# A change to a kernel

A Trainium2 kernel in raw Bass. Each change is traced through the code before it is run; then its result is given, and at the end why.

## The inputs

From the reference program:

~~~python
kernel_name = 'mk_xattn_ffn_d1_seqx_r8_d9cb2f'
~~~

The reference program's inputs, by name, type and shape:

~~~text
x: float32 [16, 128, 256]
ctx_2048: float32 [16, 128, 256]
mask_BxS2_ff1: float32 [16, 128]
L0_xattn_Wq: float32 [256, 256]
L0_xattn_bq: float32 [256]
L0_xattn_Wk: float32 [256, 256]
L0_xattn_bk: float32 [256]
L0_xattn_Wv: float32 [256, 256]
L0_xattn_bv: float32 [256]
L0_xattn_Wqf: float32 [64, 16]
L0_xattn_Wkf: float32 [64, 16]
L0_xattn_Wo: float32 [256, 256]
L0_xattn_bo: float32 [256]
L0_ffn_gate_w: float32 [256, 8]
L0_ffn_w1: float32 [8, 256, 896]
L0_ffn_w2: float32 [8, 896, 256]
L0_ffn_w3: float32 [8, 256, 896]
~~~

## The kernel

This version passes the check below. Parts that the changes do not touch are left out, as marked.

~~~python
from contextlib import ExitStack
import concourse.bass as bass
from concourse import mybir
P = 128
T, D = 2048, 256
NT = T // P
NPR = NT // 2
KD = D // P
NH, HD, FD = 16, 16, 64
HALF = NH * FD // KD
QUART = HALF // 2
PAIRS = NH // 2
AUG = HD + 1
E, M = 8, 896
MB = M // P
MC = M // 2
ROW = D + 2
CAP = T + P
PAD_AT = E * CAP
CUT = (0, 2, 6, 12, NT)
EARLY = ((0, 0, 5), (1, 0, 5), (1, P, 5), (0, P, 6))
AHEAD = len(EARLY)
LIMITS = {5: (P, 2 * P), 6: (2 * P, 2 * P)}
SURE = 2 * T // P
MOST = SURE + E + AHEAD
TILES = MOST + 2
W13, W2 = KD * M, MB * D
WALL = 2 * W13 + W2
PIECE = 896
PIECES = WALL // PIECE
# ... lines 31 to 39 left out
def build(nc, x, ctxT, maskT, wqT, bq, wkT, bk, wvT, bv, bdq, bdk, woT, bo, gate, w1, w2, w3, out):
    bucket = nc.dram_tensor("bucket", [PAD_AT + P, ROW], F32, kind="Internal").ap()
    with ExitStack() as stack:
        def sb(name, shape, dt=F32):
            return stack.enter_context(nc.sbuf_tensor(name, shape, dt))
        def sem(name):
            return stack.enter_context(nc.semaphore(name))
# ... lines 47 to 53 stand in the diff
        ones = sb("ones", [P, P], BF16)
        before = sb("before", [P, P], BF16)
        expert_no = sb("expert_no", [P, E])
# ... lines 57 to 59 left out
        next_free, short = sb("next_free", [P, E]), sb("short", [P, E])
        minus_half = sb("minus_half", [P, NT])
        pad_rows = sb("pad_rows", [P, ROW])
# ... lines 63 to 93 stand in the diff
        silu_first = sb("silu_first", [P, 1])
        prob = sb("prob", [P, 2, E])
        best, best_i, best_f = sb("best", [P, 2, 8]), sb("best_i", [P, 2, 8], U32), sb("best_f", [P, 2, 2])
# ... lines 97 to 105 left out
        tab_count = sb("tab_count", [1, E], I32)
# ... lines 107 to 113 left out
        tab_row, tab_expert, tab_first, tab_active = (
# ... lines 115 to 117 left out
        g_hi = halves[:, 0:M].rearrange("p (k n) -> p k n", n=P)
        g_lo = halves[:, M:2 * M].rearrange("p (k n) -> p k n", n=P)
        y = qf[:, 4:8, :]
        x_in = x_all[:, 0:4 * ROW].rearrange("p (u d) -> p u d", u=4)
# ... lines 122 to 128 left out
        wk_halves, wv_halves, wo_halves, bdk_halves, bdq_halves = (
            sem(n) for n in ("wk_halves", "wv_halves", "wo_halves", "bdk_halves", "bdq_halves"))
        c_hi_ready, c_lo_ready = sem("c_hi_ready"), sem("c_lo_ready")
        raw_loaded, hi_ready, expert_ready = sem("raw_loaded"), sem("hi_ready"), sem("expert_ready")
# ... lines 133 to 145 left out
        x2T_done, x2T_ready, logits_done = sem("x2T_done"), sem("x2T_ready"), sem("logits_done")
# ... lines 147 to 152 left out
        pad_stored, pads_first = [sem(f"pad_stored{i}") for i in range(3)], sem("pads_first")
        gate_pass = sem("gate_pass")
        x_in_loaded = [sem(f"x_in_loaded{i}") for i in range(4)]
        xT_done, x_hi_ready, x_lo_ready = sem("xT_done"), sem("x_hi_ready"), sem("x_lo_ready")
        h_done, silu_ready, g_ready = sem("h_done"), sem("silu_ready"), sem("g_ready")
        gT_done, g_hi_ready, g_lo_ready = sem("gT_done"), sem("g_hi_ready"), sem("g_lo_ready")
        y_done, y_ready, y_added = sem("y_done"), sem("y_ready"), sem("y_added")
        def settle(eng):
            eng.sem_inc(gate_pass, 1)
        def tiles_of_mixture(eng, step):
            for t in range(AHEAD, 8):
# ... lines 164 to 167 left out
            with eng.Fori(SURE // 4, MOST // 4) as r:
                def tile_if_used(i):
                    go = eng.value_load(tab_active[0:1, bass.ds(4 * r + i, 1)], min_val=0, max_val=1)
# ... lines 171 to 175 left out
        def last_tile(eng, drain):
            n = tiles_used(eng)
            for v in range(4):
                with eng.If(eng.value_load(tab_last[0:1, v:v + 1], min_val=0, max_val=1)):
# ... lines 180 to 183 left out
        def tiles_used(eng):
            return eng.value_load(tab_used[0:1, 0:1], min_val=0, max_val=MOST - SURE) + SURE
        def early(t):
            return isinstance(t, int) and t < AHEAD
        def rows_bank(t):
            return bank[4 if isinstance(t, int) and t < 2 else 7]
        def g_banks(t):
            return ((bank[4], 0, 4), (bank[6 if early(t) else 5], 4, MB))
        def out_bank(i):
            return bank[7 if i == NPR - 1 else 2]
        def weight_rows(e):
            return (
                (0, W13, w1[e].rearrange("(k p) m -> p k m", p=P), M),
                (W13, W13, w3[e].rearrange("(k p) m -> p k m", p=P), M),
                (2 * W13, W2, w2[e].rearrange("(k p) m -> p k m", p=P), D),
# ... lines 199 to 209 left out
        def _(sp):
            def load_x(i):
                a, b = CUT[i], CUT[i + 1]
# ... lines 213 to 220 stand in the diff
            def load_early(t):
                e, row, pairs = EARLY[t]
                for odd in range(2):
                    sp.wait_ge(scattered[odd], 64 * ((pairs + 1 - odd) // 2))
                sp.dma_start(x_in[:, t, :], bucket[e * CAP + row:e * CAP + row + P, :]).then_inc(x_in_loaded[t], 16)
            sp.dma_start(c_in[:], context(0)).then_inc(c_loaded, 16)
# ... lines 227 to 230 left out
            sp.dma_start(wq_s[:], wqT.rearrange("(k p) n -> p k n", p=P)).then_inc(wq_loaded, 16)
# ... lines 232 to 234 left out
            sp.dma_start(c_in[:], context(1)).then_inc(c_loaded, 16)
            sp.dma_start(wo_s, woT.rearrange("(k p) n -> p k n", p=P)).then_inc(wo_loaded, 16)
            sp.dma_start(bo_s[:], bo.to_broadcast([P, D])).then_inc(out_w_loaded, 16)
# ... lines 238 to 241 left out
            for e, row, _ in EARLY:
                sp.dma_start(bucket[e * CAP + row:e * CAP + row + P, :], pad_rows[:]).then_inc(pads_first, 16)
            sp.dma_start(out[T:T + P, :], pad_rows[:, 0:D]).then_inc(x2_stored[0], 16)
            sp.dma_start(bucket[PAD_AT:PAD_AT + P, :], pad_rows[:]).then_inc(pad_stored[1], 16)
# ... lines 246 to 249 left out
            sp.wait_ge(wo_halves, 2)
            load_expert(0)
            for i in range(NPR):
                if i >= 2:
                    store_x2(i - 2)
                if i == 5:
                    sp.wait_ge(expert_ready, 1)
                    load_expert(1)
                if i + 2 < NPR:
                    sp.wait_ge(c_lo_ready, i + 2)
                    sp.dma_start(c_in[:], context(i + 2)).then_inc(c_loaded, 16)
# ... lines 261 to 263 left out
            sp.wait_ge(expert_ready, 2)
            load_expert(2)
# ... lines 266 to 289 stand in the diff
            def inverse_root(r, var, half, step_sem, done):
                pool.tensor_scalar(r[0], var, EPS, None, ALU.add).then_inc(step_sem, 1)
                pool.wait_ge(step_sem, done + 1)
                pool.tensor_tensor(r[1], r[0], half, ALU.pow).then_inc(step_sem, 1)
                pool.wait_ge(step_sem, done + 2)
                pool.tensor_tensor(r[2], r[1], r[1], ALU.mult).then_inc(step_sem, 1)
                pool.wait_ge(step_sem, done + 3)
                pool.tensor_tensor(r[3], r[2], r[0], ALU.mult).then_inc(step_sem, 1)
                pool.wait_ge(step_sem, done + 4)
                pool.tensor_scalar(r[2], r[3], -0.5, 1.5, ALU.mult, ALU.add).then_inc(step_sem, 1)
                pool.wait_ge(step_sem, done + 5)
                pool.tensor_tensor(r[4], r[1], r[2], ALU.mult).then_inc(step_sem, 1)
            def inverse_roots_x(c):
                a, b = CUT[c], CUT[c + 1]
                pool.wait_ge(mv_ready, b)
                inverse_root([rs1[:, i, a:b] for i in range(5)], mv[:, a:b, 1], minus_half[:, a:b], rs1_step, 6 * c)
# ... lines 306 to 308 left out
            def low_context(i):
                pool.wait_ge(c_hi_ready, i + 1)
                pool.tensor_tensor(c_lo[:], c_in[:], c_hi[:].bitcast(F32), ALU.subtract).then_inc(c_lo_ready, 1)
            def add_out_bias(i):
# ... lines 313 to 316 left out
                pool.tensor_tensor(both, both, bo_s[:].rearrange("p (n d) -> p n d", n=1).to_broadcast([P, 2, D]),
# ... lines 318 to 323 left out
            def scatter(i):
                if i == 0:
                    pool.wait_ge(pads_first, 16 * AHEAD)
# ... lines 327 to 330 left out
                for o in range(2):
                    for k in range(2):
                        pool.indirect_dma_start(out=bucket, out_offset=bass.IndirectOffsetOnAxis(ap=slot[:, o, k:k + 1], axis=0),
                                                in_=rows[i % 2][:, o, k, :], in_offset=None).then_inc(scattered[i % 2], 16)
            def low_piece(e, j):
                pool.wait_ge(hi_ready, PIECES * e + j + 1)
                at = (e % 2) * WALL + j * PIECE
                last = pool.tensor_tensor(w_lo[:, at:at + PIECE], raw[:, j * PIECE:(j + 1) * PIECE],
                                          w_hi[:, at:at + PIECE].bitcast(F32), ALU.subtract)
                if j == PIECES - 1:
                    last.then_inc(expert_ready, 1)
            pool.memset(pad_rows[:], 0.0).then_inc(zeroed, 1)
# ... lines 343 to 350 left out
            pool.memset(v_aug[:], 1.0)
            pool.memset(kv[:], 0.0)
            pool.iota(pad_rows[:, D:D + 1].bitcast(U32), pattern=[[0, 1]], base=T, channel_multiplier=1).then_inc(consts_ready, 1)
            low_context(0)
            inverse_roots_x(0)
# ... lines 356 to 358 left out
            pool.iota(expert_base[:], pattern=[[CAP, E]], base=0, channel_multiplier=0, allow_small_or_imprecise_dtypes=True)
            pool.iota(steps[:], pattern=[[0, E], [P, NT]], base=0, channel_multiplier=0, allow_small_or_imprecise_dtypes=True)
            for i in LIMITS:
                pool.memset(limit[i][:, 2:E], 0.0)
                for e in range(2):
                    pool.memset(limit[i][:, e:e + 1], float(e * CAP + LIMITS[i][e]))
            pool.memset(cap_step[:, 0:1], float(CAP))
            pool.memset(cap_step[:, 1:2], float(CAP - 2 * P))
            pool.memset(cap_step[:, 2:E], float(CAP))
            pool.iota(tile_no[:], pattern=[[1, TILES]], base=-AHEAD, channel_multiplier=0,
                      allow_small_or_imprecise_dtypes=True).then_inc(consts_ready, 1)
            inverse_roots_x(1)
            low_context(1)
            add_out_bias(0)
# ... lines 373 to 382 stand in the diff
                    token_numbers(i - 2)
                if i + 1 < NPR:
# ... lines 385 to 387 left out
                    low_piece(0, 2 * i - 4)
                    low_piece(0, 2 * i - 3)
# ... lines 390 to 397 stand in the diff
                if tile_live(t, -1):
                    pool.wait_ge(y_added, 16 * t)
                if not isinstance(t, int):
                    settle(pool)
                pool.indirect_dma_start(out=out, out_offset=bass.IndirectOffsetOnAxis(ap=x_in[:, v, D:D + 1].bitcast(U32), axis=0),
                                        in_=y[:, v, :], in_offset=None, compute_op=ALU.add).then_inc(y_added, 16)
            def mix(t, u):
                if not tile_live(t, -1):
                    return
                first = pool.value_load(tab_first[0:1, bass.ds(t, 1)], min_val=0, max_val=1)
                def low_halves(parts):
                    with pool.If(first):
                        e = pool.value_load(tab_expert[0:1, bass.ds(t, 1)], min_val=1, max_val=E - 2)
                        at = pool.snap(((e + 1) % 2) * WALL)
                        for i in parts:
                            pool.wait_ge(hi_ready, PIECES * e + (PIECES + 2 * i + 2))
                            last = low_part(at, i)
                        if i == 2:
                            last.then_inc(expert_ready, 1)
# ... lines 417 to 435 left out
            pool.wait_ge(y_added, 16 * n)
        @block.tensor
        def _(pe):
# ... lines 439 to 443 left out
            def project_keys(i):
                pe.wait_ge(c_lo_ready, i + 1)
                if i == 0:
                    pe.wait_ge(wk_halves, 2)
                else:
                    pe.wait_ge(xnT_ready, i + 1)
                for h in range(KD):
                    for k in range(KD):
                        last = halves_product(bank[4][:, h * 2 * P:(h + 1) * 2 * P],
                                              (wk_hi[:, k, h * P:(h + 1) * P], wk_lo[:, k, h * P:(h + 1) * P]),
                                              (c_hi[:, k, :], c_lo[:, k, :]), k == 0, k == KD - 1)
                last.then_inc(k_done, 1)
            def project_queries(i):
# ... lines 457 to 461 left out
                for h in range(KD):
                    for k in range(KD):
                        last = nc.tensor.matmul(bank[5][:, h * 2 * P:(h + 1) * 2 * P], wq_s[:, k, h * P:(h + 1) * P],
                                                xnT[:, k, :], start=(k == 0), stop=(k == KD - 1))
                last.then_inc(q_done, 1)
            def key_features(i):
# ... lines 468 to 474 left out
                for o in range(2):
                    for h in range(KD):
                        for part in range(3):
                            for g in range(2):
                                at = slice(64 * g, 64 * g + 64)
                                last = nc.tensor.matmul(bank[2 * o + g][:, h * 2 * P:(h + 1) * 2 * P],
                                                        (kT_lo if part == 1 else kT_hi)[at, h, o * P:(o + 1) * P],
                                                        (bdk_lo if part == 2 else bdk_hi)[at, :],
# ... lines 483 to 485 left out
            def query_features(i):
                pe.wait_ge(qT_lo_ready, i + 1)
                pe.wait_ge(kf_ready, 4 * (i + 1))
                if i == 0:
                    pe.wait_ge(bdq_halves, 2)
                for h in range(KD):
                    for part in range(3):
                        for r in range(4):
                            at = slice(32 * r, 32 * r + 32)
                            last = nc.tensor.matmul(bank[r][:, h * 2 * P:(h + 1) * 2 * P],
                                                    (bdq_lo if part == 2 else bdq_hi)[at, :],
                                                    (qT_lo if part == 1 else qT_hi)[at, h, :],
                                                    start=(part == 0), stop=(part == 2))
                            if h == KD - 1 and part == 2:
                                last.then_inc(qf_done, 1)
            def project_values(i):
                pe.wait_ge(kT_lo_ready, i + 1)
                if i == 0:
                    pe.wait_ge(wv_halves, 2)
                for o in range(2):
                    for k in range(KD):
                        last = halves_product(bank[4][:, o * D:(o + 1) * D],
                                              (c_hi[:, k, o * P:(o + 1) * P], c_lo[:, k, o * P:(o + 1) * P]),
                                              (wv_hi[:, k, :], wv_lo[:, k, :]), k == 0, k == KD - 1)
                last.then_inc(v_done, 1)
            def transpose_x(i):
                pe.wait_ge(xn_ready, i + 1)
                if i > 0:
                    pe.wait_ge(v_ready, i)
                b = bank[7] if i == 0 else bank[4]
                for o in range(2):
                    for k in range(KD):
                        at = k * 2 * P + o * P
                        last = nc.tensor.transpose(b[:, at:at + P], xn[:, o, k * P:(k + 1) * P], ident[:])
                last.then_inc(tr_done, 1)
            def transpose_x2(i):
# ... lines 522 to 526 left out
                for o in range(2):
                    for k in range(KD):
                        at = k * 2 * P + o * P
                        last = nc.tensor.transpose(bank[5][:, at:at + P], rows[i % 2][:, o, 0, k * P:(k + 1) * P], ident[:])
                last.then_inc(x2T_done, 1)
            def gather(i, o):
# ... lines 533 to 540 left out
                for j in range(PAIRS):
                    for half in range(2):
                        last = nc.tensor.matmul(bank[6 + o][half * FD:(half + 1) * FD, j * AUG:(j + 1) * AUG],
                                                kf[:, o, (2 * j + half) * FD:(2 * j + half + 1) * FD],
                                                v_m[:, o, 2 * j + half, :], start=True, stop=True)
                last.then_inc(kv_done, 1)
            def read(i, o):
                pe.wait_ge(kv_ready, 2 * i + o + 1)
                pe.wait_ge(qf_ready, 4 * (i + 1))
                for j in range(PAIRS):
                    last = nc.tensor.matmul(bank[6 + o][:, j * 2 * AUG:(j + 1) * 2 * AUG], qf[:, j, o * P:(o + 1) * P],
                                            kv[:, o, j, :], start=True, stop=True)
                if o == 1:
                    last.then_inc(qkv_done, 1)
            def logits(i):
# ... lines 556 to 558 left out
                for o in range(2):
                    for k in range(KD):
                        for half in range(2):
                            at = o * P + half * (P // 2)
                            last = nc.tensor.matmul(bank[5][half * (P // 2):(half + 1) * (P // 2), o * E:(o + 1) * E],
                                                    x2T[:, k, at:at + P // 2], gate_s[:, k, :],
                                                    start=(k == 0), stop=(k == KD - 1))
                last.then_inc(logits_done, 1)
            def transpose_attention(i):
                pe.wait_ge(att_ready, i + 1)
                for o in range(2):
                    for k in range(KD):
                        at = k * 2 * P + o * P
                        last = nc.tensor.transpose(bank[7][:, at:at + P],
                                                   att[:, o].rearrange("p h d -> p (h d)")[:, k * P:(k + 1) * P], ident[:])
                last.then_inc(attT_done, 1)
            def project_attention(i):
                pe.wait_ge(attT_lo_ready, i + 1)
                if i == 0:
                    pe.wait_ge(wo_halves, 2)
                if i + 1 < NPR:
                    pe.wait_ge(qf_ready, 4 * (i + 1) + 1)
                for o in range(2):
                    for k in range(KD):
                        last = halves_product(out_bank(i)[:, o * D:(o + 1) * D],
                                              (attT_hi[:, k, o * P:(o + 1) * P], attT_lo[:, k, o * P:(o + 1) * P]),
                                              (wo_hi[:, k, :], wo_lo[:, k, :]), k == 0, k == KD - 1)
                last.then_inc(proj_done, 1)
            def rank(i):
                pe.wait_ge(chosen_ready, i + 1)
                pe.wait_ge(exp_ready, i + 1)
                if i >= 1:
                    pe.wait_ge(counted_step, 2 * i)
                so_far = counted[i % 2]
                nc.tensor.matmul(bank[5][:, 0:E], before[:], chosen[:, 0, :], start=True, stop=False)
                nc.tensor.matmul(bank[5][:, 0:E], ones[:], so_far[:], start=False, stop=True)
                nc.tensor.matmul(bank[5][:, E:2 * E], before[:], chosen[:, 1, :], start=True, stop=False)
                nc.tensor.matmul(bank[5][:, E:2 * E], ones[:], chosen[:, 0, :], start=False, stop=False)
                last = nc.tensor.matmul(bank[5][:, E:2 * E], ones[:], so_far[:], start=False, stop=True)
                if i in LIMITS:
                    last = nc.tensor.matmul(bank[5][:, 2 * E:3 * E], ones[:], so_far[:], start=True, stop=True)
                if i == NPR - 1:
                    nc.tensor.matmul(bank[5][:, 2 * E:3 * E], ones[:], so_far[:], start=True, stop=False)
                    nc.tensor.matmul(bank[5][:, 2 * E:3 * E], ones[:], chosen[:, 0, :], start=False, stop=False)
                    last = nc.tensor.matmul(bank[5][:, 2 * E:3 * E], ones[:], chosen[:, 1, :], start=False, stop=True)
                last.then_inc(rank_done, 1)
            pe.wait_ge(consts_ready, 1)
# ... lines 606 to 620 stand in the diff
                    transpose_x(i + 1)
                key_features(i)
                read(i - 1, 1)
                if i >= 2:
                    transpose_x2(i - 2)
                query_features(i)
                if i >= 2:
                    logits(i - 2)
                transpose_attention(i - 1)
                if i + 1 < NPR:
                    project_keys(i + 1)
# ... lines 632 to 639 stand in the diff
                    pe.wait_ge(v_ready, NPR)
                if isinstance(t, int) and t == 2:
                    pe.wait_ge(x2_ready, NPR)
                for k in range(KD):
                    last = nc.tensor.transpose(rows_bank(t)[:, k * P:(k + 1) * P], x_in[:, u, k * P:(k + 1) * P], ident[:])
                last.then_inc(xT_done, 1)
            def slot_at(t):
                if early(t):
                    return EARLY[t][0], EARLY[t][0] % 2 * WALL
                e = pe.value_load(tab_expert[0:1, bass.ds(t, 1)], min_val=0, max_val=E - 1)
                return e, pe.snap((e % 2) * WALL)
            def hidden(t, c):
                e, at = slot_at(t)
                if c == 0:
                    pe.wait_ge(x_lo_ready, t + 1)
                    pe.wait_ge(expert_ready, e + 1)
                if isinstance(t, int) and t == 0 and c == 0:
                    pe.wait_ge(x2_ready, NPR - 1)
                for k in range(KD):
                    for part, stationary in enumerate((x_hi, x_lo)):
                        for b, of in ((c, 0), (2 + c, W13)):
                            for w in ((w_hi, w_lo) if part == 0 else (w_hi,)):
                                last = nc.tensor.matmul(bank[b][:, 0:MC], stationary[:, k, :],
                                                        w[:, bass.ds(at + (of + k * M + c * MC), MC)],
                                                        start=(k == 0 and part == 0 and w is w_hi),
                                                        stop=(k == KD - 1 and part == 1))
# ... lines 666 to 675 stand in the diff
                                                    w[:, bass.ds(at + (2 * W13 + k * D), D)],
                                                    start=(k == 0 and part == 0 and w is w_hi),
                                                    stop=(k == MB - 1 and part == 1))
                last.then_inc(y_done, 1)
            def g_transposes(t):
                for i, (b, first, end) in enumerate(g_banks(t)):
                    if early(t):
# ... lines 683 to 686 left out
                    for k in range(first, end):
                        if k in (0, MC // P):
                            pe.wait_ge(g_ready, 2 * t + (1 if k == 0 else 2))
                        at = (k - first) * P
                        last = nc.tensor.transpose(b[:, at:at + P], g[:, k * P:(k + 1) * P], ident[:])
                    last.then_inc(gT_done, 1)
            def mix(t, u):
                for c in range(2):
                    hidden(t, c)
                x_transposes(t + 1, (u + 1) % 4)
# ... lines 697 to 704 stand in the diff
            transpose_x2(NPR - 2)
            x_transposes(1, 1)
# ... lines 707 to 712 left out
            rank(NPR - 2)
# ... lines 714 to 720 left out
            rank(NPR - 1)
# ... lines 722 to 734 left out
        def _(act):
            def high_weights(loaded, n, hi, of, ready):
                act.wait_ge(loaded, n)
                nc.scalar.copy(hi, of).then_inc(ready, 1)
            def high_context(i):
                act.wait_ge(c_loaded, 16 * (i + 1))
                if i > 0:
                    act.wait_ge(v_done, i)
                nc.scalar.copy(c_hi[:], c_in[:]).then_inc(c_hi_ready, 1)
            def add_bias(b, dst, bias, done, ready, i):
                act.wait_ge(done, i + 1)
# ... lines 746 to 749 left out
            def masked_values(i):
                act.wait_ge(v_ready, i + 1)
                if i > 0:
                    act.wait_ge(kv_done, 2 * i)
                for o in range(2):
                    s = 2 * i + o
                    nc.scalar.activation(v_m[:, o].rearrange("p h c -> p (h c)"), v_aug[:, o].rearrange("p h c -> p (h c)"),
                                         ACT.Copy, scale=mask_s[:, s:s + 1]).then_inc(v_m_ready, 1)
# ... lines 758 to 762 left out
            def query_features(i, r):
                act.wait_ge(qf_done, 4 * i + 4)
                nc.scalar.activation(qf[:].rearrange("p (h r) n -> p r h n", r=4)[:, r],
                                     bank[r][:].rearrange("p (h n) -> p h n", h=KD), ACT.Relu).then_inc(qf_ready, 1)
            def evacuate_transposes(i):
                act.wait_ge(tr_done, i + 1)
                b = bank[7] if i == 0 else bank[4]
                nc.scalar.copy(flat(xnT), b[:]).then_inc(xnT_ready, 1)
            def evacuate_x2(i):
                act.wait_ge(x2T_done, i + 1)
                nc.scalar.copy(flat(x2T), bank[5][:]).then_inc(x2T_ready, 1)
# ... lines 774 to 779 left out
            def high_attention(i):
                act.wait_ge(attT_done, i + 1)
                nc.scalar.copy(flat(attT_hi), bank[7][:]).then_inc(attT_ready, 1)
            def evacuate_kv(i, o):
                act.wait_ge(kv_done, 2 * i + o + 1)
                for half in range(2):
                    lo = half * FD
                    last = nc.scalar.copy(kv[lo:lo + FD, o, :, half * AUG:(half + 1) * AUG],
                                          bank[6 + o][lo:lo + FD, 0:PAIRS * AUG].rearrange("p (j c) -> p j c", c=AUG))
                last.then_inc(kv_ready, 1)
            def high_piece(e, j):
                act.wait_ge(raw_loaded, 48 * (e + 1))
                at = (e % 2) * WALL + j * PIECE
                nc.scalar.copy(w_hi[:, at:at + PIECE], raw[:, j * PIECE:(j + 1) * PIECE]).then_inc(hi_ready, 1)
# ... lines 794 to 798 left out
            high_context(0)
            act.dma_start(bv_s[:], bv.to_broadcast([P, D])).then_inc(v_bias_loaded, 16)
            for dst, src in ((bq_s, bq), (mask_s, maskT)):
                act.dma_start(dst[:], src).then_inc(q_bias_loaded, 16)
            high_weights(wv_loaded, 16, wv_hi, wv_s, wv_halves)
            act.wait_ge(k_bias_loaded, 16)
            add_bias(4, kT_hi, bk_s, k_done, kT_ready, 0)
# ... lines 806 to 819 stand in the diff
            for i in range(1, NPR):
                if 2 <= i <= 4:
# ... lines 822 to 826 left out
                if i + 1 < NPR:
                    high_context(i + 1)
                masked_values(i)
                add_bias(5, qT_hi, bq_s, q_done, qT_ready, i)
                if i + 1 < NPR:
                    evacuate_transposes(i + 1)
# ... lines 833 to 836 left out
                query_features(i, 2)
# ... lines 838 to 842 left out
                for r in (0, 1, 3):
                    query_features(i, r)
                for o in range(2):
                    evacuate_kv(i, o)
            def load(t, u):
                at = act.value_load(tab_row[0:1, bass.ds(t, 1)], min_val=0, max_val=PAD_AT)
                if tile_live(t, -4):
                    act.wait_ge(y_added, 16 * (t - 3))
                act.dma_start(x_in[:, u, :], bucket[bass.ds(at, P), :]).then_inc(x_in_loaded[u], 16)
            def evacuate_x(t):
                act.wait_ge(xT_done, t + 1)
                nc.scalar.copy(x_hi.rearrange("p k n -> p (k n)"), rows_bank(t)[:, 0:D]).then_inc(x_hi_ready, 1)
            def evacuate_y(t, v):
                act.wait_ge(y_done, t + 1)
                if tile_live(t, -4):
                    act.wait_ge(y_added, 16 * (t - 3))
                nc.scalar.activation(y[:, v, :], bank[6][:, 0:D], ACT.Copy, scale=x_in[:, v, D + 1:ROW]).then_inc(y_ready, 1)
            def high_halves(first, t, part, slot_free):
                with act.If(first):
                    e = act.value_load(tab_expert[0:1, bass.ds(t, 1)], min_val=1, max_val=E - 2)
                    slot_free()
                    act.wait_ge(raw_loaded, 48 * e + 96)
# ... lines 865 to 871 stand in the diff
                    act.wait_ge(x2_stored[0], 16 * 7)
                nc.scalar.activation(silu[:, c, :], bank[c][:, 0:MC], ACT.Silu).then_inc(silu_ready, 1)
            def high_g(t):
                for i, (b, k, end) in enumerate(g_banks(t)):
                    act.wait_ge(gT_done, 2 * t + (i + 1))
                    nc.scalar.copy(g_hi[:, k:end, :].rearrange("p k n -> p (k n)"), b[:, 0:(end - k) * P]).then_inc(g_hi_ready, 1)
            def mix(t, u):
                first = act.value_load(tab_first[0:1, bass.ds(t, 1)], min_val=0, max_val=1)
# ... lines 880 to 908 left out
            silus(3, 0)
            evacuate_y(2, 2)
# ... lines 911 to 917 stand in the diff
                evacuate_y(n - 1, v)
                ahead = (v + 2) % 4
                act.wait_ge(x_in_loaded[ahead], 4 * (n + 1 - ahead) + 16)
# ... lines 921 to 923 left out
        def _(dve):
# ... lines 925 to 932 left out
            def normalise(i):
# ... lines 934 to 937 left out
                for o in range(2):
                    s = 2 * i + o
                    last = nc.vector.tensor_scalar(xn[:, o, :], x_all[:, s * D:(s + 1) * D], mv[:, s, 0:1], rs1[:, 4, s:s + 1],
                                                   ALU.subtract, ALU.mult)
                last.then_inc(xn_ready, 1)
            def low_weights(ready, lo, of, hi):
                dve.wait_ge(ready, 1)
                nc.vector.tensor_tensor(lo, of, hi.bitcast(F32), ALU.subtract).then_inc(ready, 1)
            def low_channels(lo, hi, of, bias, ready, done, i):
                dve.wait_ge(ready, i + 1)
                for h in range(KD):
                    last = nc.vector.scalar_tensor_tensor(out=lo[:, h, :], in0=of[:, h * 2 * P:(h + 1) * 2 * P],
                                                          scalar=bias[:, h:h + 1], in1=hi[:, h, :].bitcast(F32),
                                                          op0=ALU.add, op1=ALU.subtract)
                last.then_inc(done, 1)
            def values(i):
                dve.wait_ge(v_done, i + 1)
                if i == 0:
                    dve.wait_ge(v_bias_loaded, 16)
                    dve.wait_ge(consts_ready, 1)
                else:
                    dve.wait_ge(v_m_ready, 2 * i)
                nc.vector.tensor_tensor(v_aug[:, :, :, 0:HD], bank[4][:].rearrange("p (o h d) -> p o h d", o=2, d=HD),
                                        bv_s[:].rearrange("p (o h d) -> p o h d", o=1, d=HD).to_broadcast([P, 2, NH, HD]),
                                        ALU.add).then_inc(v_ready, 1)
# ... lines 963 to 975 left out
            def normalise2(i):
# ... lines 977 to 979 left out
                for o in range(2):
                    s = 2 * i + o
                    last = nc.vector.tensor_scalar(
                        rows[i % 2][:, o, :, 0:D],
                        x_all[:, s * D:(s + 1) * D].rearrange("p (k d) -> p k d", k=1).to_broadcast([P, 2, D]),
                        mv2[:, o, 0:1], rs2[:, 4, o:o + 1], ALU.subtract, ALU.mult)
                last.then_inc(xn2_ready, 1)
            def attend(i):
                dve.wait_ge(qkv_done, i + 1)
                o = twin[:].rearrange("p (o n) -> p o n", o=2)[:, :, 0:NH * AUG].rearrange("p o (h c) -> p o h c", c=AUG)
                nc.vector.tensor_scalar(den[:], o[:, :, :, HD:AUG].rearrange("p o h c -> p o (h c)"), 1e-8, None,
# ... lines 991 to 996 left out
                nc.vector.tensor_tensor(att[:], o[:, :, :, 0:HD],
                                        rden[:].rearrange("p o (h c) -> p o h c", c=1).to_broadcast([P, 2, NH, HD]),
                                        ALU.mult).then_inc(att_ready, 1)
            def low_attention(i):
                dve.wait_ge(attT_ready, i + 1)
                nc.vector.tensor_tensor(flat(attT_lo), bank[7][:], flat(attT_hi).bitcast(F32), ALU.subtract).then_inc(attT_lo_ready, 1)
            def maxima(i):
                dve.wait_ge(logits_done, i + 1)
# ... lines 1005 to 1022 left out
            def choices(i):
                n = 7 * i
                dve.wait_ge(top_step, n + 4)
                nc.vector.tensor_copy(best_f[:], best_i[:, :, 0:2]).then_inc(top_step, 1)
                dve.wait_ge(top_step, n + 5)
                nc.vector.reciprocal(inv_top[:], top_sum[:]).then_inc(top_step, 1)
                dve.wait_ge(top_step, n + 6)
                if i == 0:
                    dve.wait_ge(consts_ready, 2)
                nc.vector.tensor_tensor(
                    pick[:].rearrange("p o k e -> p (o k) e"),
                    expert_no[:].rearrange("p (n e) -> p n e", n=1).to_broadcast([P, 4, E]),
                    best_f[:].rearrange("p o (k e) -> p (o k) e", e=1).to_broadcast([P, 4, E]),
                    ALU.is_equal).then_inc(slot_step, 1)
                dve.wait_ge(slot_step, 3 * i + 1)
                if i >= 1:
                    dve.wait_ge(counted_step, 2 * i)
                nc.vector.tensor_tensor(chosen[:], pick[:, :, 0, :], pick[:, :, 1, :], ALU.add).then_inc(chosen_ready, 1)
                dve.wait_ge(top_step, n + 7)
                nc.vector.tensor_tensor(rows[i % 2][:, :, :, D + 1:ROW].rearrange("p o k n -> p o (k n)"), best[:, :, 0:2],
                                        inv_top[:].rearrange("p (o k) -> p o k", k=1).to_broadcast([P, 2, 2]),
                                        ALU.mult).then_inc(weights_ready, 1)
# ... lines 1045 to 1079 left out
            def split_x(t):
                dve.wait_ge(x_hi_ready, t + 1)
                nc.vector.tensor_tensor(x_lo.rearrange("p k n -> p (k n)"), rows_bank(t)[:, 0:D],
                                        x_hi.rearrange("p k n -> p (k n)").bitcast(F32), ALU.subtract).then_inc(x_lo_ready, 1)
            def gates(t, c):
                dve.wait_ge(silu_ready, 2 * t + (c + 1))
                nc.vector.tensor_tensor(g[:, c * MC:(c + 1) * MC], bank[2 + c][:, 0:MC], silu[:, c, :],
                                        ALU.mult).then_inc(g_ready, 1)
# ... lines 1088 to 1097 stand in the diff
                split_x(t + 1)
                low_g(t)
            dve.wait_ge(wk_loaded, 16)
            nc.vector.tensor_copy(wk_hi, wk_s).then_inc(wk_halves, 1)
            low_weights(wk_halves, wk_lo, wk_s, wk_hi)
# ... lines 1103 to 1105 left out
            low_weights(bdk_halves, bdk_lo[:], bdk_s, bdk_hi[:])
# ... lines 1107 to 1109 left out
            low_weights(wv_halves, wv_lo, wv_s, wv_hi)
            statistics(CUT[1], CUT[2])
# ... lines 1112 to 1131 stand in the diff
                    normalise2(i - 2)
                if i in (3, 4):
                    statistics(CUT[3] + 2 * (i - 3), CUT[3] + 2 * (i - 2))
# ... lines 1135 to 1137 left out
                    maxima(i - 2)
                if i == 1:
                    statistics(CUT[2], CUT[2] + 3)
# ... lines 1141 to 1149 stand in the diff
            residual(NPR - 2)
            rank_slots(NPR - 3)
# ... lines 1152 to 1163 left out
            choices(NPR - 2)
# ... lines 1165 to 1173 left out
            nc.vector.tensor_tensor(n_moved[:], base(NPR - 1)[0:1, :], expert_base[0:1, :], ALU.subtract).then_inc(list_step, 1)
            best_two(NPR - 1)
            gates(2, 0)
            choices(NPR - 1)
# ... lines 1178 to 1180 left out
            done = [2]
            dve.wait_ge(list_step, 2)
            def link(ins):
                done[0] += 1
                ins.then_inc(list_step, 1)
                dve.wait_ge(list_step, done[0])
            def wide(a):
                return a.rearrange("a (o e) -> a o e", o=1).to_broadcast([1, TILES, E])
            nc.vector.tensor_copy(tab_count[:], n_row[:]).then_inc(list_ready, 1)
# ... lines 1190 to 1210 left out
            link(nc.vector.tensor_scalar(lists[:, 3, :], lists[:, 3, :], 2.0 * P, float(PAD_AT), ALU.add, ALU.min))
            nc.vector.tensor_copy(tab_row, lists[:, 3, :]).then_inc(list_ready, 1)
# ... lines 1213 to 1216 left out
            link(nc.vector.tensor_tensor(is_last, active[:, 0:MOST], active[:, 1:MOST + 1], ALU.subtract))
# ... lines 1218 to 1222 left out
            link(nc.vector.memset(lists[:, 4, 0:AHEAD + 1], 0.0))
            link(nc.vector.tensor_tensor(lists[:, 4, AHEAD + 1:TILES], lists[:, 1, AHEAD + 1:TILES], lists[:, 1, AHEAD:TILES - 1], ALU.subtract))
# ... lines 1225 to 1231 left out
def kernel(**inputs):
# ... lines 1233 to 1235 left out
    def block_diagonal(w):
        wide = np.zeros((P, HALF), w.dtype)
        for h in range(P // HD):
            wide[h * HD:(h + 1) * HD, h * FD:(h + 1) * FD] = w.T
        return wide
    i = {k: np.asarray(v) for k, v in inputs.items()}
    a = {
        "x": i["x"].reshape(T, D), "ctxT": i["ctx_2048"].reshape(T, D).T, "maskT": i["mask_BxS2_ff1"].T,
        "wqT": i["L0_xattn_Wq"].T, "bq": i["L0_xattn_bq"].reshape(KD, P).T,
        "wkT": i["L0_xattn_Wk"].T, "bk": i["L0_xattn_bk"].reshape(KD, P).T,
# ... lines 1246 to 1257 left out
~~~

## The check

Each version is built for the chip and then run in the instruction-level simulator with its race detector on. The run must end, and the outputs must be finite and agree with the reference within bounds. A version can fail by a data race, a semaphore race, a deadlock, NaN or inf, wrong values, a read of memory that it has not written, or a refusal by the build. The simulator fills memory that was never written with NaN and refuses most reads of bytes that still belong to an earlier tile.

## Change 1, to the kernel above

~~~diff
--- before.py
+++ after.py
@@ -47,7 +47,7 @@
         bank = [stack.enter_context(nc.psum_tensor(f"bank{i}", [P, 512], F32)) for i in range(6)]
         twin = stack.enter_context(nc.psum_tensor("twin", [P, 1024], F32))
         bank += [twin[:, 0:512], twin[:, 512:1024]]
-        raw = sb("raw", [P, WALL])
+        raw = sb("raw", [P, 2 * WALL])
         w_hi = sb("w_hi", [P, 2 * WALL], F32R)
         w_lo = sb("w_lo", [P, 2 * WALL], F32R)
         ident = sb("ident", [P, P])
@@ -63,31 +63,35 @@
         wk_s, wv_s, wo_s = (raw[:, i * KD * D:(i + 1) * KD * D].rearrange("p (k d) -> p k d", k=KD) for i in range(3))
         bdk_s = raw[:, 3 * KD * D:3 * KD * D + QUART]
         bdq_s = raw[:, 3 * KD * D + QUART:3 * KD * D + QUART + P]
-        wq_s = sb("wq_s", [P, KD, D])
+        lent = [WALL]
+        def lend(n):
+            lent[0] += n
+            return raw[:, lent[0] - n:lent[0]]
+        wq_s = lend(KD * D).rearrange("p (k d) -> p k d", k=KD)
         kv_halves = sb("kv_halves", [P, 4, KD, D], F32R)
         wk_hi, wk_lo, wv_hi, wv_lo = (kv_halves[:, i] for i in range(4))
         wo_hi, wo_lo = sb("wo_hi", [P, KD, D], F32R), sb("wo_lo", [P, KD, D], F32R)
         bdk_hi, bdk_lo = sb("bdk_hi", [P, QUART], F32R), sb("bdk_lo", [P, QUART], F32R)
         bdq_hi, bdq_lo = sb("bdq_hi", [P, P], F32R), sb("bdq_lo", [P, P], F32R)
         bq_s, bk_s = sb("bq_s", [P, KD]), sb("bk_s", [P, KD])
-        bv_s, bo_s = sb("bv_s", [P, D]), sb("bo_s", [P, D])
+        bv_s, bo_s = lend(D), lend(D)
         gate_s = sb("gate_s", [P, KD, E])
         mask_s = sb("mask_s", [P, NT])
         x_all = sb("x_all", [P, NT * D])
         stats, mv, rs1 = sb("stats", [P, NT, 6]), sb("mv", [P, NT, 2]), sb("rs1", [P, 5, NT])
         stats2, mv2, rs2 = sb("stats2", [P, 2, 6]), sb("mv2", [P, 2, 2]), sb("rs2", [P, 5, 2])
-        c_in = sb("c_in", [P, KD, 2 * P])
-        xn = sb("xn", [P, 2, D])
-        xnT = sb("xnT", [P, KD, 2 * P])
+        c_in = lend(KD * 2 * P).rearrange("p (k n) -> p k n", k=KD)
+        xn = lend(2 * D).rearrange("p (o d) -> p o d", o=2)
+        xnT = lend(KD * 2 * P).rearrange("p (k n) -> p k n", k=KD)
         c_hi, c_lo, qT_hi, qT_lo, kT_hi, kT_lo, attT_hi, attT_lo = (
             sb(n, [P, KD, 2 * P], F32R)
             for n in ("c_hi", "c_lo", "qT_hi", "qT_lo", "kT_hi", "kT_lo", "attT_hi", "attT_lo"))
-        v_aug, v_m = sb("v_aug", [P, 2, NH, AUG]), sb("v_m", [P, 2, NH, AUG])
+        v_aug, v_m = (lend(2 * NH * AUG).rearrange("p (o h c) -> p o h c", o=2, h=NH) for _ in range(2))
         qf, kf = sb("qf", [P, PAIRS, 2 * P]), sb("kf", [P, 2, NH * FD])
-        kv = sb("kv", [P, 2, PAIRS, 2 * AUG])
+        kv = lend(2 * PAIRS * 2 * AUG).rearrange("p (o j c) -> p o j c", o=2, j=PAIRS)
         den, rden = sb("den", [P, 2, NH]), sb("rden", [P, 2, NH])
-        att = sb("att", [P, 2, NH, HD])
-        x2T = sb("x2T", [P, KD, 2 * P])
+        att = lend(2 * NH * HD).rearrange("p (o h d) -> p o h d", o=2, h=NH)
+        x2T = lend(KD * 2 * P).rearrange("p (k n) -> p k n", k=KD)
         rows = [sb(f"rows{i}", [P, 2, 2, ROW]) for i in range(2)]
         neg_max = sb("neg_max", [P, 2])
         ex, ex_sum, inv_sum = sb("ex", [P, 2, E]), sb("ex_sum", [P, 2]), sb("inv_sum", [P, 2])
@@ -213,8 +217,11 @@
                 sp.dma_start(x_all[:, a * D:b * D].rearrange("p (n d) -> p n d", d=D),
                              x[a * P:b * P, :].rearrange("(n p) d -> p n d", p=P)).then_inc(x_loaded[i], 16)
             def load_expert(e):
+                place = WALL if e > 2 and e % 2 else 0
+                if e:
+                    sp.wait_ge(raw_loaded, 48 * e)
                 for at, n, src, width in weight_rows(e):
-                    sp.dma_start(raw[:, at:at + n].rearrange("p (k m) -> p k m", m=width), src).then_inc(raw_loaded, 16)
+                    sp.dma_start(raw[:, place + at:place + at + n].rearrange("p (k m) -> p k m", m=width), src).then_inc(raw_loaded, 16)
             def store_x2(i):
                 sp.wait_ge(x2_ready, i + 1)
                 sp.dma_start(two_rows(i), x_pair(i).rearrange("p (n d) -> p n d", d=D)).then_inc(x2_stored[i // 6], 16)
@@ -266,24 +273,29 @@
             store_x2(NPR - 2)
             load_early(3)
             store_x2(NPR - 1)
+            def pad(e):
+                n = sp.value_load(tab_count[0:1, e:e + 1], min_val=0, max_val=T)
+                sp.dma_start(bucket[bass.ds(n + e * CAP, P), :], pad_rows[:]).then_inc(pad_stored[min(e, 2)], 16)
+            def load_first(t):
+                at = sp.value_load(tab_row[0:1, t:t + 1], min_val=0, max_val=PAD_AT)
+                sp.wait_ge(y_added, 16 * (t - 3))
+                sp.dma_start(x_in[:, t % 4, :], bucket[bass.ds(at, P), :]).then_inc(x_in_loaded[t % 4], 16)
             sp.wait_ge(list_ready, 1)
-            for e in range(E):
-                n = sp.value_load(tab_count[0:1, e:e + 1], min_val=0, max_val=T)
-                done = pad_stored[0 if e == 0 else 1 if e < 4 else 2]
-                sp.dma_start(bucket[bass.ds(n + e * CAP, P), :], pad_rows[:]).then_inc(done, 16)
+            pad(0)
+            pad(1)
             for odd in range(2):
                 sp.wait_ge(scattered[odd], 32 * NPR)
             sp.wait_ge(list_ready, 3)
-            for t in range(AHEAD, AHEAD + 2):
-                at = sp.value_load(tab_row[0:1, t:t + 1], min_val=0, max_val=PAD_AT)
-                sp.wait_ge(y_added, 16 * (t - 3))
-                if t == AHEAD:
-                    sp.wait_ge(pad_stored[0], 16)
-                else:
-                    sp.wait_ge(pad_stored[1], 16 * 4)
-                sp.dma_start(x_in[:, t % 4, :], bucket[bass.ds(at, P), :]).then_inc(x_in_loaded[t % 4], 16)
-            for e in range(3, E):
-                sp.wait_ge(expert_ready, e)
+            sp.wait_ge(pad_stored[0], 16)
+            load_first(AHEAD)
+            for e in range(2, E):
+                pad(e)
+            sp.wait_ge(pad_stored[1], 16 * 2)
+            load_first(AHEAD + 1)
+            sp.wait_ge(logits_done, NPR)
+            load_expert(3)
+            for e in range(4, E):
+                sp.wait_ge(expert_ready, e - 1)
                 load_expert(e)
         @block.gpsimd
         def _(pool):
@@ -373,10 +385,6 @@
             for i in range(1, NPR):
                 if i >= 2:
                     inverse_roots_x2(i - 2)
-                if i == 2:
-                    inverse_roots_x(2)
-                if i == 5:
-                    inverse_roots_x(3)
                 if i >= 3:
                     scatter(i - 3)
                 if i >= 2:
@@ -390,8 +398,12 @@
                 if i >= 6:
                     for j in range(3):
                         low_piece(1, 3 * (i - 6) + j)
+                if i == 1:
+                    inverse_roots_x(2)
+                if i == 4:
+                    inverse_roots_x(3)
             def low_part(at, i):
-                return pool.tensor_tensor(w_lo[:, bass.ds(at + i * W13, W13)], raw[:, i * W13:(i + 1) * W13],
+                return pool.tensor_tensor(w_lo[:, bass.ds(at + i * W13, W13)], raw[:, bass.ds(at + i * W13, W13)],
                                           w_hi[:, bass.ds(at + i * W13, W13)].bitcast(F32), ALU.subtract)
             def add(t, v):
                 pool.wait_ge(y_ready, t + 1)
@@ -606,15 +618,17 @@
             project_keys(0)
             transpose_x(0)
             key_features(0)
+            project_values(0)
             project_queries(0)
-            project_values(0)
+            transpose_x(1)
             query_features(0)
-            transpose_x(1)
+            project_keys(1)
             gather(0, 0)
-            project_keys(1)
             gather(0, 1)
             for i in range(1, NPR):
                 project_values(i)
+                if i >= 3:
+                    rank(i - 3)
                 read(i - 1, 0)
                 project_queries(i)
                 if i + 1 < NPR:
@@ -632,8 +646,6 @@
                 gather(i, 0)
                 project_attention(i - 1)
                 gather(i, 1)
-                if 2 <= i < NPR - 1:
-                    rank(i - 2)
             def x_transposes(t, u):
                 pe.wait_ge(x_in_loaded[u], 16 * (t // 4 + 1))
                 if isinstance(t, int) and t == 0:
@@ -666,10 +678,11 @@
                 last.then_inc(h_done, 1)
             def output(t):
                 _, at = slot_at(t)
-                pe.wait_ge(g_lo_ready, t + 1)
                 if tile_live(t, -1):
                     pe.wait_ge(y_ready, t)
                 for k in range(MB):
+                    if k in (0, g_banks(t)[1][1]):
+                        pe.wait_ge(g_lo_ready, 2 * t + (1 if k == 0 else 2))
                     for part, stationary in enumerate((g_hi, g_lo)):
                         for w in ((w_hi, w_lo) if part == 0 else (w_hi,)):
                             last = nc.tensor.matmul(bank[6][:, 0:D], stationary[:, k, :],
@@ -697,8 +710,8 @@
                 output(t - 1)
                 g_transposes(t)
             x_transposes(0, 0)
+            read(NPR - 1, 0)
             rank(NPR - 3)
-            read(NPR - 1, 0)
             hidden(0, 0)
             read(NPR - 1, 1)
             hidden(0, 1)
@@ -806,14 +819,16 @@
             evacuate_transposes(0)
             for b in range(4):
                 key_features(0, b)
+            high_context(1)
             act.wait_ge(q_bias_loaded, 32)
+            masked_values(0)
             add_bias(5, qT_hi, bq_s, q_done, qT_ready, 0)
-            high_context(1)
-            masked_values(0)
-            for r in (2, 0, 1, 3):
+            evacuate_transposes(1)
+            for r in (2, 0):
                 query_features(0, r)
-            evacuate_transposes(1)
             add_bias(4, kT_hi, bk_s, k_done, kT_ready, 1)
+            for r in (1, 3):
+                query_features(0, r)
             evacuate_kv(0, 0)
             evacuate_kv(0, 1)
             high_weights(wo_loaded, 16, wo_hi[:], wo_s, wo_halves)
@@ -865,7 +880,7 @@
                     at = act.snap(((e + 1) % 2) * WALL)
                     for i in range(2):
                         of = part * W13 + i * PIECE
-                        nc.scalar.copy(w_hi[:, bass.ds(at + of, PIECE)], raw[:, of:of + PIECE]).then_inc(hi_ready, 1)
+                        nc.scalar.copy(w_hi[:, bass.ds(at + of, PIECE)], raw[:, bass.ds(at + of, PIECE)]).then_inc(hi_ready, 1)
             def silus(t, c):
                 act.wait_ge(h_done, 2 * t + (c + 1))
                 if isinstance(t, int) and t == 0 and c == 0:
@@ -911,7 +926,7 @@
             silus(3, 1)
             high_g(3)
             evacuate_x(4)
-            act.wait_ge(pad_stored[2], 16 * (E - 4))
+            act.wait_ge(pad_stored[2], 16 * (E - 2))
             act.wait_ge(list_ready, 7)
             tiles_of_mixture(act, mix)
             def drain(n, v):
@@ -1088,10 +1103,9 @@
             def low_g(t):
                 for i, (b, k, end) in enumerate(g_banks(t)):
                     dve.wait_ge(g_hi_ready, 2 * t + (i + 1))
-                    last = nc.vector.tensor_tensor(g_lo[:, k:end, :].rearrange("p k n -> p (k n)"), b[:, 0:(end - k) * P],
-                                                   g_hi[:, k:end, :].rearrange("p k n -> p (k n)").bitcast(F32),
-                                                   ALU.subtract)
-                last.then_inc(g_lo_ready, 1)
+                    nc.vector.tensor_tensor(g_lo[:, k:end, :].rearrange("p k n -> p (k n)"), b[:, 0:(end - k) * P],
+                                            g_hi[:, k:end, :].rearrange("p k n -> p (k n)").bitcast(F32),
+                                            ALU.subtract).then_inc(g_lo_ready, 1)
             def mix(t, u):
                 for c in range(2):
                     gates(t, c)
@@ -1112,20 +1126,21 @@
             dve.wait_ge(bdq_loaded, 64)
             nc.vector.tensor_copy(bdq_hi[:], bdq_s).then_inc(bdq_halves, 1)
             low_weights(bdq_halves, bdq_lo[:], bdq_s, bdq_hi[:])
+            values(0)
             normalise(1)
             dve.wait_ge(q_bias_loaded, 32)
             low_channels(qT_lo, qT_hi, bank[5], bq_s, qT_ready, qT_lo_ready, 0)
-            values(0)
-            low_weights(wo_halves, wo_lo[:], wo_s, wo_hi[:])
             low_channels(kT_lo, kT_hi, bank[4], bk_s, kT_ready, kT_lo_ready, 1)
             for i in range(1, NPR):
                 if i >= 2:
                     residual(i - 2)
                     statistics2(i - 2)
+                values(i)
                 if i >= 3:
                     rank_slots(i - 3)
                     slots(i - 3)
-                values(i)
+                if i == 1:
+                    low_weights(wo_halves, wo_lo[:], wo_s, wo_hi[:])
                 if i + 1 < NPR:
                     normalise(i + 1)
                 if i >= 2:
@@ -1141,9 +1156,10 @@
                 low_attention(i - 1)
                 if i >= 2:
                     best_two(i - 2)
-                    choices(i - 2)
                 if i + 1 < NPR:
                     low_channels(kT_lo, kT_hi, bank[4], bk_s, kT_ready, kT_lo_ready, i + 1)
+                if i >= 2:
+                    choices(i - 2)
                 if i == 1:
                     statistics(CUT[2] + 3, CUT[3])
             split_x(0)
~~~

### Trace

1. Hunks in order.
- `raw` doubles to 2*WALL.
- `wq_s, bv_s, bo_s, c_in, xn, xnT, v_aug, v_m, kv, att, x2T` become views of its upper half.
- `load_expert` gains `place` and a wait on `raw_loaded`.
- SP pads are regrouped over `pad_stored`; expert 3 waits `logits_done`.
- Pool moves `inverse_roots_x(2)` and `(3)`. `low_part` and `high_halves` read `raw` at `at`.
- PE reorders the prologue, `rank` and `read(NPR-1, 0)`.
- `output` waits `g_lo_ready` twice, and `low_g` increments it twice.
- ACT reorders the prologue and waits `16 * (E - 2)`.
- DVE moves `values`, `low_weights(wo_halves...)` and `choices`.

2. Do the lent views fit? W13 = 2*896 = 1792 and W2 = 7*256 = 1792, so WALL = 5376. The views take 512+256+256+512+512+512+544+544+544+512+512 = 5216 floats, 160 below the end. SBUF grows by (5376-5216)*4 = 640 bytes per partition; the total cannot be formed. The startup weights in the lower half end at 1536+256+128 = 1920, so the two sets are disjoint. The dtypes stay F32 and the starts stay 4-byte aligned.

3. Are the views written before they are read? `memset(v_aug[:], 1.0)` and `memset(kv[:], 0.0)` cover those two. `xnT` and `x2T` get whole 512-column copies. `v_m`, `xn`, `att` and `c_in` are written whole. `bv_s`, `bo_s` and `wq_s` are loaded by DMA. No unwritten byte appears.

4. Are all views dead when expert 3 lands at WALL? SP runs `sp.wait_ge(logits_done, NPR)` first. `logits(7)` is the last reader of `x2T`. It depends on `x2T_ready`, then `transpose_x2(7)`, `normalise2(7)` and `residual(7)`. Behind those stand the attention of pair 7 (`att`, `kv`, `v_m`, `v_aug`, `bv_s`) and its bias add (`bo_s`). The readers of `wq_s`, `xnT`, `xn` and `c_in` come earlier still. The Trainium skill's TensorE page says matmuls complete in program order, so the PE readers are finished too.

5. Expert slots. Experts 0, 1 and 2 load at 0, 3 at WALL, 4 at 0 and 5 at WALL. `high_halves` for current expert e converts e+1 with `at = ((e + 1) % 2) * WALL`: e=1 gives expert 2 at 0, and e=2 gives expert 3 at WALL. `load_expert(4)` waits `expert_ready` 3, so expert 2 is split; `load_expert(7)` waits 6, so expert 5 is split. `raw_loaded` is 48*e before the next three increments, so ACT's `48 * e + 96` cannot be met by a later load.

6. Pad counts. `pad_stored[0]` gets 16 from `pad(0)`. `pad_stored[1]` gets the `PAD_AT` store plus `pad(1)`, 32, against `16 * 2`. `pad_stored[2]` gets e=2..7, 96, against `16 * (E - 2)`. Tile 5 now waits only for pads 0 and 1. The early tiles took two tiles each of experts 0 and 1, and tile 5 belongs to them.

7. Can the pool moves deadlock? `inverse_roots_x(2)` at the end of i=1 waits `mv_ready` 12, from DVE's `statistics(CUT[2] + 3, CUT[3])` at the end of i=1. DVE gets there through `low_channels(..., 2)`, whose `low_context(2)` the pool appears to issue earlier in i=1. `inverse_roots_x(3)` at the end of i=4 waits 16, from DVE's i=4 statistics. First use is `normalise(6)` at i=5. The cycle does not form.

8. Prologue. `project_values(0)` gives `v_done`; DVE's `values(0)` gives `v_ready` 1; then `normalise(1)`, `transpose_x(1)` into bank 4 and ACT's `evacuate_transposes(1)`. That evacuation overwrites `xnT` after `add_bias(5, ...)` saw `q_done` 1. `project_keys(1)` waits `xnT_ready` 2, so bank 4 is free. `query_features(0)` needs `qT_lo_ready` 1, which DVE gives without bank 4. SP's `wo_halves` 2 now comes at DVE's i=1 after `values(1)`, which needs contexts 0 and 1 only.

9. `rank(i - 3)` for i=3..7 covers 0..4, and rank 5 follows `read(7, 0)`. `choices(i - 3)` runs on DVE in iteration i-1, after keys that need no rank. `rank_slots(i - 3)` reads bank 5 before `project_queries(i)` must overwrite it; that wait is in left-out lines, and the order rank then queries is unchanged.

10. `output` is next. Old: one wait for both halves of `g_lo`. New: k=0 waits `2 * t + 1`, k=4 waits `2 * t + 2`. For t≥4 the banks are 4 and 5 while the output goes to bank 6, which is harmless. For early t, `g_banks` gives `(bank[6 if early(t) else 5], 4, MB)`, so transposes 4..6 lie in bank 6, columns 0:384.

11. What orders the first output matmul of tile 0 after the readers of those transposes? It writes `bank[6][:, 0:D]`, columns 0:256, with `start`. `g_lo_ready` 1 says DVE finished bank 4 only. ACT's second `high_g` copy and DVE's second subtraction both read bank 6 and may still be pending. `y_ready` t concerns the previous tile. The k=4 wait comes after k=0..3 have already written.

12. Could an intervening wait cover it? `hidden(1, 0)` waits `x_lo_ready` 2. Tile 1's rows use bank 4, transposed at `x_transposes(1, 1)` before `g_transposes(0)` takes bank 4, so `split_x(1)` precedes `low_g(0)` and does not cover its second half. For tile 3, ACT prints `high_g(3)` before `evacuate_x(4)`, which may order that tile's ACT read. The PE and DVE orders of tiles 0 to 3 are left out, so an incidental ordering through `rank` or `x2_ready` remains possible. None is printed.

13. Consequence: the PSUM page says two engines on one bank and quadrant at once raise a collision, and readers get wrong data. `g_lo` and `g_hi` for k = 4 and 5 could also be taken from output sums. The race detector would meet the unordered pair first.

14. Weighing: lending, expert slots, pads and prologue close. The open fault is bank 6 in early tiles, where the halved wait removes the only printed edge. The forecast is a data race on bank 6, tempered by the left-out order of the early tiles.

Verdict before the run: it fails with a data race (chance of passing: 45 in 100).

### Result

The version failed with a data race.

~~~text
PsumBankConflict: PSUM bank conflict (core 0): PE WRITE(twin) and the earlier Activation READ(twin) both use PSUM bank 6, partitions 0-31, and nothing orders them: the earlier instruction is Activation instruction #216 and engine PE is only synchronized with Activation instructions through #215.
Prior Instruction I-8859 : ACT TensorCopy wait:S[gT_done]>=2 out=[dt.float32r@kv_halves_set+512:[[2048, 128], [1, 384]]] in=[dt.float32@twin_set:[[1024, 128], [1, 384]]]  update:S[g_hi_ready]++1
Current Instruction I-4306 :  PE Matmult wait:S[g_lo_ready]>=1 out=[dt.float32@twin_set:[[1024, 128], [1, 256]]] in=[dt.float32r@w_hi_set+3584:[[10752, 128], [1, 256]], dt.float32r@kv_halves_set:[[2048, 128], [1, 128]]] start_tensor_calc=True stop_tensor_calc=False tile_size=(128, 128) tile_position=(0, 0) 
~~~

## Trying a fix

Step 11 found it: the PE matmul over columns 0:256 of bank 6 is `output(0)` past `g_lo_ready` >= 1, and ACT #216, waiting `gT_done` >= 2, is `high_g(0)`'s second copy of columns 0:384. Early tiles must await both halves before k = 0.

~~~diff
--- before.py
+++ after.py
@@ -683,5 +683,5 @@
                 for k in range(MB):
                     if k in (0, g_banks(t)[1][1]):
-                        pe.wait_ge(g_lo_ready, 2 * t + (1 if k == 0 else 2))
+                        pe.wait_ge(g_lo_ready, 2 * t + (1 if k == 0 and not early(t) else 2))
                     for part, stationary in enumerate((g_hi, g_lo)):
                         for w in ((w_hi, w_lo) if part == 0 else (w_hi,)):
~~~

DVE's second increment follows its own bank 6 read, which waited for ACT's second copy, so `2 * t + 2` orders both readers before the first output matmul of tiles 0 to 3. Later tiles keep the split wait, since their second half lies in bank 5. No count or space changes, and neither increment needs the output that waits for it. The remaining risk is a fault hidden behind this one, in the lent views or the left-out order, which seems small. Chance of passing: 86 in 100.

The patched version passed the check.

The pass confirms that ACT's and DVE's reads of bank 6 now precede `output` in tiles 0 to 3; the patched version was not run on a chip. The patch cures the fault. Tiles 0 to 2 give up starting k = 0 to 3 while the second half is still being split; tiles from 4 keep the split wait. One wait for `2 * t + 2` before the loop would order the early tiles equally.

## Why change 1 failed

The rule is in the message and on the Trainium skill's PSUM page: two engines on one bank and quadrant at once collide, and colliding readers mostly get wrong data. In the kernel before the change `g_lo_ready` rose once per tile, after the last subtraction, and `output` waited for it before any matmul. The results on a chip could be wrong too where the accesses overlap in time, and the matmul can also overwrite values not yet copied (not run).

The trace in hindsight. The forecast was right. Step 11 decided it, on the bank layout in step 10. The result settles the doubt of step 12 for tile 0: no left-out line orders ACT's bank 6 read before the output. The message names the ACT read; the DVE read is unordered by the same reasoning. No run shows the fault in tiles 1 and 2 by itself, since the first run stopped at tile 0. Steps 7, 8, 9 and 12 leaned partly on left-out lines. The pass of the patched version agrees with the closing of lending, slots, pads and prologue, in the simulator only and for the inputs of the check.

To carry over. When one completion wait is split into per-part waits, check not only that each part's input is ready but whether the consumer's destination bank still holds another part that other engines must read. Run the bank choice for the special tiles as well as the general ones.
